# A change to a kernel

A Trainium2 kernel in raw Bass. Each change is traced through the code before it is run; then its result is given, and at the end why.

## The inputs

The reference program's inputs, by name, type and shape:

~~~text
dense_ctx: float32 [512, 16]
ids: int32 [512, 32]
tbl_0: float32 [125000, 64]
tbl_1: float32 [1000, 64]
tbl_2: float32 [12500, 64]
tbl_3: float32 [1000, 64]
tbl_4: float32 [1250, 64]
tbl_5: float32 [12500, 64]
tbl_6: float32 [12500, 64]
tbl_7: float32 [1000, 64]
tbl_8: float32 [12500, 64]
tbl_9: float32 [125000, 64]
tbl_10: float32 [1250, 64]
tbl_11: float32 [1250, 64]
tbl_12: float32 [12500, 64]
tbl_13: float32 [1250, 64]
tbl_14: float32 [1000, 64]
tbl_15: float32 [1000, 64]
tbl_16: float32 [1250, 64]
tbl_17: float32 [125000, 64]
tbl_18: float32 [12500, 64]
tbl_19: float32 [1000, 64]
tbl_20: float32 [1000, 64]
tbl_21: float32 [1250, 64]
tbl_22: float32 [1250, 64]
tbl_23: float32 [12500, 64]
tbl_24: float32 [12500, 64]
tbl_25: float32 [1250, 64]
tbl_26: float32 [1000, 64]
tbl_27: float32 [1000, 64]
tbl_28: float32 [1000, 64]
tbl_29: float32 [1000, 64]
tbl_30: float32 [1250, 64]
tbl_31: float32 [1000, 64]
W_top1: float32 [512, 512]
b_top1: float32 [512]
W_top2: float32 [512, 256]
b_top2: float32 [256]
W_top3: float32 [256, 1]
L0_rec_w: float32 [496, 64, 64]
~~~

## The kernel

This version passes the check below.

~~~python
from contextlib import ExitStack
import numpy as np
import concourse.bass as bass
from concourse import mybir
F32 = mybir.dt.float32
F32R = mybir.dt.float32r
I32 = mybir.dt.int32
U32 = mybir.dt.uint32
ALU = mybir.AluOpType
ACT = mybir.ActivationFunctionType
P = 128
FIELDS = 32
EMB = 64
BATCH = 512
BCH = BATCH // P
DENSE = 16
H1, H2 = 512, 256
N1, N2 = H1 // P, H2 // P
BLOCKS = []
for _x in range(1, FIELDS):
    _ms = list(range((_x + 1) // 2))
    if len(BLOCKS) % 2:
        _last = BLOCKS[-1][1]
        _ms.remove(_last)
        _ms.insert(0, _last)
    BLOCKS += [(_x, _m) for _m in _ms]
NB = len(BLOCKS)
QUADS = NB // 4
ZCH = QUADS // 16
CH = 16
WCH = NB // CH
WCOLS = CH * P
STEPS_PER_W = CH // 4
assert NB == 256 and ZCH * P == FIELDS * (FIELDS - 1) // 2 + DENSE
HALVED = 16
HB = BATCH // 2
PARTS = [(x, b, HB) for b in (0, HB) for x in range(HALVED)] + [(x, 0, BATCH) for x in range(HALVED, FIELDS)]
NP = len(PARTS)
NH = sum(x < HALVED for x, _ in BLOCKS)
STEPS = [(n, b, HB) for b in (0, HB) for n in range(0, NH, 4)] + [(n, 0, BATCH) for n in range(NH, NB, 4)]
assert NH == 64
def part_of(n, b):
    x = BLOCKS[n][0]
    return next(j for j, p in enumerate(PARTS) if p[:2] == (x, b))
FIRST, LAST = {}, {}
for _t, (_n, _b, _) in enumerate(STEPS):
    for _i in range(4):
        FIRST.setdefault(part_of(_n + _i, _b), _t)
        LAST[part_of(_n + _i, _b)] = _t
def splits(j):
    return sum(x > 0 for x, _, _ in PARTS[:j + 1])
def half(n):
    x, m = BLOCKS[n]
    return 2 * m + 1 == x
def z_row(n, r):
    q, c = divmod(n, 4)
    return (q // 16) * P + 32 * c + 2 * (q % 16) + r
ER = 10
XR = 4
RAWR = 3
WSR = 7
AHEAD = 2
L_AHEAD = 3
W_AFTER = [1, 3, 6]
H_START = 2
H_AHEAD = 2
L_DVE = 6
L_POOL_FROM = 33
PREP = {0: -1}
for _j in range(1, NP):
    PREP[_j] = max(-1, FIRST.get(_j, FIRST.get(_j + 1)) - AHEAD, LAST.get(_j - XR, -1), PREP[_j - 1])
    assert PREP[_j] < FIRST.get(_j, NB)
PREPS = {t: [j for j in range(NP) if PREP[j] == t] for t in range(-1, len(STEPS))}
W_FIRST = [min(t for t, s in enumerate(STEPS) if s[0] // CH == k) for k in range(WCH)]
W_LAST = [max(t for t, s in enumerate(STEPS) if s[0] // CH == k) for k in range(WCH)]
L_PIECES = {t: [] for t in range(-1, len(STEPS))}
for _i in range(STEPS_PER_W * (L_DVE - 1)):
    _k = 1 + _i // STEPS_PER_W
    L_PIECES[max(0, min(_i, W_FIRST[_k] - L_AHEAD))].append((_k, _i % STEPS_PER_W))
H_AT = [-1]
for _k in range(1, WCH):
    _t = min(t for t in L_PIECES if (_k, 0) in L_PIECES[t]) if _k < L_DVE else W_FIRST[_k] - 9
    H_AT.append(max(-1, _t - H_AHEAD, H_AT[-1], W_LAST[_k - WSR] + 1 if _k >= WSR else -1))
H_CHUNKS = {t: [k for k in range(WCH) if H_AT[k] == t] for t in range(-1, len(STEPS))}
Z_LAST = [max(t for t, s in enumerate(STEPS) if s[0] // 64 == c) for c in range(ZCH)]
L_POOL = {j: [] for j in range(NP)}
for _k in range(L_DVE, WCH):
    L_POOL[min(NP - 1, L_POOL_FROM + 2 * (_k - L_DVE))].append(_k)
def dlrm_tower(nc, tables, ids, w, dense, w1, b1, w2, b2, w3, ident, out):
    with ExitStack() as ctx:
        def sb(name, shape, dt=F32):
            return ctx.enter_context(nc.sbuf_tensor(name, shape, dt))
        def ps(name, shape):
            return ctx.enter_context(nc.psum_tensor(name, shape, F32))
        def sem(name):
            return ctx.enter_context(nc.semaphore(name))
        idx = sb("idx", [P, BCH, FIELDS], I32)
        identity = sb("identity", [P, P])
        emb = sb("emb", [P, ER, BCH, 2, EMB])
        eT = sb("eT", [P, FIELDS // 2, BATCH])
        xh = sb("xh", [P, XR, BATCH], F32R)
        xl = sb("xl", [P, XR, BATCH], F32R)
        raw = sb("raw", [P, RAWR, WCOLS])
        ws = sb("ws", [P, WSR, WCOLS], F32R)
        prod = sb("prod", [P, 2, 4, BATCH])
        select = sb("select", [P, 64])
        zT = sb("zT", [P, ZCH, BATCH])
        denseT = sb("denseT", [P, ZCH, BATCH])
        w1s = sb("w1s", [P, ZCH, H1])
        w2s = sb("w2s", [P, N1, H2])
        w3s = sb("w3s", [P, N2])
        b1s = sb("b1s", [P, N1])
        b2s = sb("b2s", [P, N2])
        h1 = prod[:, len(STEPS) % 2, :, :]
        h2 = sb("h2", [P, N2, BATCH])
        y = sb("y", [1, BATCH])
        pu = ps("pu", [P, 4, BATCH])
        pt = ps("pt", [P, 2, BATCH])
        pz = ps("pz", [P, 2, BATCH])
        s_idx = sem("idx_in")
        s_ident = sem("identity_in")
        s_emb = [sem(f"emb_in{j}") for j in range(NP)]
        s_raw = [sem(f"raw_in{i}") for i in range(RAWR)]
        s_dense = [sem(f"dense_in{c}") for c in range(ZCH)]
        s_mlp = sem("mlp_in")
        zeroed = sem("select_zeroed")
        selected = sem("select_ready")
        wh_ready = sem("w_high_ready")
        wl_dve = sem("w_low_by_vector")
        wl_pool = sem("w_low_by_gpsimd")
        e_twice = sem("e_twice")
        xt_ready = sem("transposed")
        xh_ready = sem("x_high_ready")
        et_ready = sem("eT_ready")
        xl_ready = sem("x_low_ready")
        u_ready = sem("u_ready")
        mult_done = sem("mult_done")
        sum_done = sem("sum_done")
        z_out = sem("z_in_sbuf")
        h1_ready = sem("h1_ready")
        h1_act = sem("h1_by_scalar")
        h1_dve = sem("h1_by_vector")
        h2_ready = sem("h2_ready")
        h2_act = sem("h2_by_scalar")
        h2_dve = sem("h2_by_vector")
        y_ready = sem("y_ready")
        y_out = sem("y_in_sbuf")
        stored = sem("stored")
        block = ctx.enter_context(nc.Block())
        def wl_wait(eng, k):
            if k < L_DVE:
                eng.wait_ge(wl_dve, k + 1)
            else:
                eng.wait_ge(wl_pool, k + 1 - L_DVE)
        def u_of(t, i):
            cols = STEPS[t][2]
            if cols == HB:
                return pu[:, (2 * t + i) % 4, :].rearrange("p (n b) -> p n b", n=2)
            return pu[:, 2 * i:2 * i + 2, :]
        def layer1(n):
            return pt[:, n, :] if n < 2 else pu[:, n, :]
        @block.sync
        def _(sp):
            sp.dma_start(idx[:], ids).then_inc(s_idx, 16)
            sp.dma_start(identity[:], ident).then_inc(s_ident, 16)
            for k in range(WCH):
                if 1 <= k <= RAWR:
                    sp.wait_ge(s_emb[W_AFTER[k - 1]], 16 * (HB // P))
                if k >= RAWR:
                    sp.wait_ge(wh_ready, k - RAWR + 1)
                    wl_wait(sp, k - RAWR)
                for h in range(2):
                    sp.dma_start(raw[EMB * h:EMB * (h + 1), k % RAWR, :],
                                 w[:, k * WCOLS:(k + 1) * WCOLS]).then_inc(s_raw[k % RAWR], 16)
                if k >= 4 and (k - 4) % 3 == 0 and (k - 4) // 3 < ZCH:
                    c = (k - 4) // 3
                    sp.dma_start(denseT[:, c, :], dense[:, c, :]).then_inc(s_dense[c], 16)
                if k >= WCH - ZCH:
                    c = k - (WCH - ZCH)
                    sp.dma_start(w1s[:, c, :], w1[:, c, :]).then_inc(s_mlp, 16)
            sp.dma_start(w2s[:], w2).then_inc(s_mlp, 16)
            sp.dma_start(w3s[:], w3).then_inc(s_mlp, 16)
            sp.dma_start(b1s[:], b1).then_inc(s_mlp, 16)
            sp.dma_start(b2s[:], b2).then_inc(s_mlp, 16)
            sp.wait_ge(y_out, 1)
            sp.dma_start(out, y[:]).then_inc(stored, 16)
            sp.wait_ge(stored, 16)
        def low_part(eng, k, a, b):
            high = ws[EMB:P, k % WSR, a:b]
            return eng.tensor_tensor(high, raw[EMB:P, k % RAWR, a:b], high.bitcast(F32), ALU.subtract)
        @block.gpsimd
        def _(pool):
            pool.wait_ge(s_idx, 16)
            landed = 0
            for j, (x, b, n) in enumerate(PARTS):
                if j >= ER:
                    pool.wait_ge(xt_ready, j - ER + 1)
                for c in range(b // P, (b + n) // P):
                    nc.gpsimd.indirect_dma_start(
                        out=emb[:, j % ER, c - b // P, 0, :], out_offset=None, in_=tables[x],
                        in_offset=bass.IndirectOffsetOnAxis(ap=idx[:, c, x:x + 1].bitcast(U32), axis=0),
                    ).then_inc(s_emb[j], 16)
                if L_POOL[j]:
                    for i in range(landed, j + 1):
                        pool.wait_ge(s_emb[i], 16 * (PARTS[i][2] // P))
                    landed = j + 1
                for k in L_POOL[j]:
                    pool.wait_ge(wh_ready, k + 1)
                    low_part(nc.gpsimd, k, 0, WCOLS).then_inc(wl_pool, 1)
                if L_POOL[j] and j < NP - 1:
                    pool.wait_ge(wl_pool, L_POOL[j][-1] - L_DVE + 1)
        @block.scalar
        def _(act):
            def split_w(k):
                act.wait_ge(s_raw[k % RAWR], 32 * (k // RAWR + 1))
                if k >= WSR:
                    act.wait_ge(u_ready, 2 * (W_LAST[k - WSR] + 1))
                nc.scalar.copy(ws[:, k % WSR, :], raw[:, k % RAWR, :]).then_inc(wh_ready, 1)
            def twice(j):
                n = PARTS[j][2] // P
                act.wait_ge(s_emb[j], 16 * n)
                nc.scalar.copy(emb[:, j % ER, 0:n, 1, :], emb[:, j % ER, 0:n, 0, :]).then_inc(e_twice, 1)
            def prepare(j):
                x, b, n = PARTS[j]
                act.wait_ge(xt_ready, j + 1)
                if x > 0:
                    if LAST.get(j - XR, -1) >= 0:
                        act.wait_ge(u_ready, 2 * (LAST[j - XR] + 1))
                    nc.scalar.copy(xh[:, j % XR, 0:n], pt[:, j % 2, 0:n]).then_inc(xh_ready, 1)
                h = slice(EMB * (x % 2), EMB * (x % 2) + EMB)
                nc.scalar.copy(eT[h, x // 2, b:b + n], pt[h, j % 2, 0:n]).then_inc(et_ready, 1)
            for t in range(-1, len(STEPS)):
                for k in H_CHUNKS[t]:
                    if t >= 0 or k == 0:
                        split_w(k)
                for j in PREPS[t]:
                    twice(j)
                    prepare(j)
                    if j == H_START:
                        for k in H_CHUNKS[-1][1:]:
                            split_w(k)
            act.wait_ge(s_mlp, (ZCH + 4) * 16)
            for n in range(0, N1, 2):
                act.wait_ge(h1_ready, n + 1)
                nc.scalar.activation(h1[:, n, :], layer1(n), ACT.Relu, bias=b1s[:, n:n + 1]).then_inc(h1_act, 1)
            for n in range(0, N2, 2):
                act.wait_ge(h2_ready, n + 1)
                nc.scalar.activation(h2[:, n, :], pu[:, n, :], ACT.Relu, bias=b2s[:, n:n + 1]).then_inc(h2_act, 1)
            act.wait_ge(y_ready, 1)
            nc.scalar.copy(y[:], pz[0:1, 0, :]).then_inc(y_out, 1)
        @block.vector
        def _(dve):
            nc.vector.memset(select[:], 0.0).then_inc(zeroed, 1)
            dve.wait_ge(zeroed, 1)
            nc.vector.memset(select[0:EMB, 30:31], 1.0).then_inc(selected, 1)
            nc.vector.memset(select[EMB:P, 31:32], 1.0).then_inc(selected, 1)
            def split_w(k, part, parts):
                dve.wait_ge(wh_ready, k + 1)
                n = WCOLS // parts
                i = low_part(nc.vector, k, part * n, (part + 1) * n)
                if part == parts - 1:
                    i.then_inc(wl_dve, 1)
            def prepare(j):
                n = PARTS[j][2]
                dve.wait_ge(xh_ready, splits(j))
                dve.wait_ge(et_ready, j + 1)
                nc.vector.tensor_tensor(xl[:, j % XR, 0:n], pt[:, j % 2, 0:n], xh[:, j % XR, 0:n].bitcast(F32),
                                        ALU.subtract).then_inc(xl_ready, 1)
            def multiply(t, i):
                n, b, cols = STEPS[t]
                n, pair = n + 2 * i, 2 * t + i
                (xa, ma), (xb, mb) = BLOCKS[n], BLOCKS[n + 1]
                dve.wait_ge(u_ready, pair + 1)
                dve.wait_ge(et_ready, part_of(n + 1, b) + 1)
                if t >= 2:
                    dve.wait_ge(sum_done, t - 1)
                if ma == mb:
                    e = eT[:, ma:ma + 1, b:b + cols].broadcast_to([P, 2, cols])
                else:
                    e = eT[:, ma:mb + 1:mb - ma, b:b + cols]
                nc.vector.tensor_tensor(prod[:, t % 2, 2 * i:2 * i + 2, 0:cols], u_of(t, i), e,
                                        ALU.mult).then_inc(mult_done, 1)
            def z_rows(c):
                dve.wait_ge(s_dense[c], 16)
                dve.wait_ge(sum_done, Z_LAST[c] + 1)
                nc.vector.tensor_tensor(zT[:, c, :], pz[:, c % 2, :], denseT[:, c, :],
                                        ALU.add).then_inc(z_out, 1)
            for j in PREPS[-1]:
                if j == 1:
                    split_w(0, 0, 1)
                if PARTS[j][0] > 0:
                    prepare(j)
            for t in range(len(STEPS)):
                multiply(t, 0)
                multiply(t, 1)
                for j in PREPS[t]:
                    if PARTS[j][0] > 0:
                        prepare(j)
                for k, i in L_PIECES[t]:
                    split_w(k, i, STEPS_PER_W)
                for c in range(ZCH - 1):
                    if t == Z_LAST[c] + 2:
                        z_rows(c)
            z_rows(ZCH - 1)
            for n in range(1, N1, 2):
                dve.wait_ge(h1_ready, n + 1)
                nc.vector.tensor_scalar(h1[:, n, :], layer1(n), b1s[:, n:n + 1], 0.0, ALU.add,
                                        ALU.max).then_inc(h1_dve, 1)
            for n in range(1, N2, 2):
                dve.wait_ge(h2_ready, n + 1)
                nc.vector.tensor_scalar(h2[:, n, :], pu[:, n, :], b2s[:, n:n + 1], 0.0, ALU.add,
                                        ALU.max).then_inc(h2_dve, 1)
        @block.tensor
        def _(pe):
            def transpose(j):
                pe.wait_ge(e_twice, j + 1)
                if j >= 2:
                    pe.wait_ge(et_ready, j - 1)
                    if splits(j - 2):
                        pe.wait_ge(xl_ready, splits(j - 2))
                for c in range(PARTS[j][2] // P):
                    i = nc.tensor.transpose(pt[:, j % 2, c * P:(c + 1) * P],
                                            emb[:, j % ER, c, :, :].rearrange("p t i -> p (t i)"), identity[:])
                i.then_inc(xt_ready, 1)
            def products(t):
                n0, b, cols = STEPS[t]
                if t in W_FIRST:
                    pe.wait_ge(wh_ready, n0 // CH + 1)
                    wl_wait(pe, n0 // CH)
                for i in range(2):
                    free = 2 * t + i + 1 - (4 if cols == HB else 2)
                    if free > 0:
                        pe.wait_ge(mult_done, free)
                    for a in range(2):
                        n = n0 + 2 * i + a
                        j = part_of(n, b)
                        if FIRST[j] == t:
                            pe.wait_ge(xh_ready, splits(j))
                            pe.wait_ge(xl_ready, splits(j))
                        k, at = n // CH, n % CH * P
                        weights = ws[:, k % WSR, at:at + P]
                        u = u_of(t, i)[:, a, :]
                        nc.tensor.matmul(u, weights, xh[:, j % XR, 0:cols], start=True, stop=False)
                        mm = nc.tensor.matmul(u, weights, xl[:, j % XR, 0:cols], start=False, stop=True)
                    mm.then_inc(u_ready, 1)
            def sums(t):
                n0, b, cols = STEPS[t]
                c, s = divmod(n0 // 4, 16)
                pe.wait_ge(mult_done, 2 * t + 2)
                if s == 0 and c >= 2:
                    pe.wait_ge(z_out, c - 1)
                for a in range(4):
                    k = EMB if half(n0 + a) else P
                    i = nc.tensor.matmul(pz[32 * a:32 * a + 32, c % 2, b:b + cols],
                                         select[0:k, 30 - 2 * s:62 - 2 * s],
                                         prod[0:k, t % 2, a, 0:cols], start=(s == 0), stop=(s == 15))
                i.then_inc(sum_done, 1)
            pe.wait_ge(s_ident, 16)
            pe.wait_ge(selected, 2)
            for j in PREPS[-1]:
                transpose(j)
            for t in range(len(STEPS)):
                products(t)
                for j in PREPS[t]:
                    transpose(j)
                if t >= 1:
                    sums(t - 1)
            def first_layer(n, chunks):
                for c in chunks:
                    i = nc.tensor.matmul(layer1(n), w1s[:, c, n * P:(n + 1) * P], zT[:, c, :],
                                         start=(c == 0), stop=(c == ZCH - 1))
                if c == ZCH - 1:
                    i.then_inc(h1_ready, 1)
            pe.wait_ge(s_mlp, (ZCH + 4) * 16)
            pe.wait_ge(z_out, ZCH - 1)
            pe.wait_ge(et_ready, NP)
            pe.wait_ge(xl_ready, splits(NP - 1))
            first_layer(0, range(ZCH - 1))
            first_layer(1, range(ZCH - 1))
            sums(len(STEPS) - 1)
            first_layer(2, range(ZCH - 1))
            pe.wait_ge(z_out, ZCH)
            for n in range(3):
                first_layer(n, [ZCH - 1])
            first_layer(3, range(ZCH))
            for c in range(N1):
                pe.wait_ge(h1_dve if c % 2 else h1_act, c // 2 + 1)
                for n in range(N2):
                    i = nc.tensor.matmul(pu[:, n, :], w2s[:, c, n * P:(n + 1) * P], h1[:, c, :],
                                         start=(c == 0), stop=(c == N1 - 1))
                    if c == N1 - 1:
                        i.then_inc(h2_ready, 1)
            for c in range(N2):
                pe.wait_ge(h2_dve if c % 2 else h2_act, c // 2 + 1)
                i = nc.tensor.matmul(pz[0:1, 0, :], w3s[:, c:c + 1], h2[:, c, :],
                                     start=(c == 0), stop=(c == N2 - 1))
            i.then_inc(y_ready, 1)
def kernel(**inputs):
    import concourse.bacc as bacc
    from concourse.bass_utils import run_bass_kernel_spmd
    w = np.asarray(inputs["L0_rec_w"])
    pair = {}
    for i in range(FIELDS - 1):
        for j in range(i + 1, FIELDS):
            pair[i, j] = len(pair)
    order = [pair[2 * m + (0 if half(n) else r), x] for n, (x, m) in enumerate(BLOCKS) for r in range(2)]
    w_blocks = np.ascontiguousarray(w[order].transpose(2, 0, 1).reshape(EMB, NB * P))
    rows = np.zeros(ZCH * P, np.int64)
    dense_rows = []
    for n, (x, m) in enumerate(BLOCKS):
        rows[z_row(n, 0)] = pair[2 * m, x]
        if half(n):
            rows[z_row(n, 1)] = len(pair) + len(dense_rows)
            dense_rows.append(z_row(n, 1))
        else:
            rows[z_row(n, 1)] = pair[2 * m + 1, x]
    w1 = np.asarray(inputs["W_top1"])[rows].reshape(ZCH, P, H1).transpose(1, 0, 2)
    dense = np.zeros((ZCH * P, BATCH), np.float32)
    dense[dense_rows] = np.asarray(inputs["dense_ctx"]).T
    dense = dense.reshape(ZCH, P, BATCH).transpose(1, 0, 2)
    arrays = {
        "ids": np.asarray(inputs["ids"]).reshape(BCH, P, FIELDS).transpose(1, 0, 2),
        "w": w_blocks,
        "dense": dense,
        "w1": w1,
        "b1": np.asarray(inputs["b_top1"]).reshape(N1, P).T,
        "w2": np.asarray(inputs["W_top2"]).reshape(N1, P, H2).transpose(1, 0, 2),
        "b2": np.asarray(inputs["b_top2"]).reshape(N2, P).T,
        "w3": np.asarray(inputs["W_top3"]).reshape(N2, P).T,
        "ident": np.eye(P, dtype=np.float32),
    }
    for f in range(FIELDS):
        arrays[f"tbl_{f}"] = np.asarray(inputs[f"tbl_{f}"])
    arrays = {f"in_{k}": np.ascontiguousarray(v) for k, v in arrays.items()}
    nc = bacc.Bacc("TRN2", target_bir_lowering=False, num_devices=1)
    aps = {k[3:]: nc.dram_tensor(k, v.shape, mybir.dt.from_np(v.dtype), kind="ExternalInput").ap()
           for k, v in arrays.items()}
    out = nc.dram_tensor("out_y", (BATCH, 1), F32, kind="ExternalOutput").ap()
    dlrm_tower(nc, [aps[f"tbl_{f}"] for f in range(FIELDS)], aps["ids"], aps["w"], aps["dense"],
               aps["w1"], aps["b1"], aps["w2"], aps["b2"], aps["w3"], aps["ident"],
               out.rearrange("b o -> o b"))
    r = run_bass_kernel_spmd(nc, [arrays], core_ids=[0])
    return r.results[0]["out_y"]
~~~

## The check

Each version is built for the chip and then run in the instruction-level simulator with its race detector on. The run must end, and the outputs must be finite and agree with the reference within bounds. A version can fail by a data race, a semaphore race, a deadlock, NaN or inf, wrong values, a read of memory that it has not written, or a refusal by the build. The simulator fills memory that was never written with NaN and refuses most reads of bytes that still belong to an earlier tile. The race detector takes semaphore waits and drains, with what follows from them, as order. Queue order serves between TensorE's matmuls and transposes, except in the row-tile case below; on another engine it does not order a compute instruction's write after an earlier compute instruction's read, whatever the distance. It also counts as data races, when nothing orders them, two engines on one PSUM bank and 32-partition quadrant, reads included; two matmuls from different row tiles of one tiling mode into one bank and quadrant; and two Pool instructions in which different Q7 cores both read or both write the same 16 partitions, the cores being counted from each operand's start partition. A wait on an engine's compute instruction covers its earlier compute instructions. Most reads of SBUF or PSUM bytes last written under another tensor's name are refused, padding included.

## Change 1, to the kernel above

~~~diff
--- before.py
+++ after.py
@@ -3,7 +3,6 @@
 import concourse.bass as bass
 from concourse import mybir
 F32 = mybir.dt.float32
-F32R = mybir.dt.float32r
 I32 = mybir.dt.int32
 U32 = mybir.dt.uint32
 ALU = mybir.AluOpType
@@ -16,76 +15,45 @@
 DENSE = 16
 H1, H2 = 512, 256
 N1, N2 = H1 // P, H2 // P
-BLOCKS = []
-for _x in range(1, FIELDS):
-    _ms = list(range((_x + 1) // 2))
-    if len(BLOCKS) % 2:
-        _last = BLOCKS[-1][1]
-        _ms.remove(_last)
-        _ms.insert(0, _last)
-    BLOCKS += [(_x, _m) for _m in _ms]
-NB = len(BLOCKS)
-QUADS = NB // 4
-ZCH = QUADS // 16
-CH = 16
-WCH = NB // CH
-WCOLS = CH * P
-STEPS_PER_W = CH // 4
-assert NB == 256 and ZCH * P == FIELDS * (FIELDS - 1) // 2 + DENSE
-HALVED = 16
-HB = BATCH // 2
-PARTS = [(x, b, HB) for b in (0, HB) for x in range(HALVED)] + [(x, 0, BATCH) for x in range(HALVED, FIELDS)]
-NP = len(PARTS)
-NH = sum(x < HALVED for x, _ in BLOCKS)
-STEPS = [(n, b, HB) for b in (0, HB) for n in range(0, NH, 4)] + [(n, 0, BATCH) for n in range(NH, NB, 4)]
-assert NH == 64
-def part_of(n, b):
-    x = BLOCKS[n][0]
-    return next(j for j, p in enumerate(PARTS) if p[:2] == (x, b))
-FIRST, LAST = {}, {}
-for _t, (_n, _b, _) in enumerate(STEPS):
-    for _i in range(4):
-        FIRST.setdefault(part_of(_n + _i, _b), _t)
-        LAST[part_of(_n + _i, _b)] = _t
-def splits(j):
-    return sum(x > 0 for x, _, _ in PARTS[:j + 1])
-def half(n):
-    x, m = BLOCKS[n]
-    return 2 * m + 1 == x
-def z_row(n, r):
-    q, c = divmod(n, 4)
-    return (q // 16) * P + 32 * c + 2 * (q % 16) + r
-ER = 10
-XR = 4
-RAWR = 3
-WSR = 7
-AHEAD = 2
-L_AHEAD = 3
-W_AFTER = [1, 3, 6]
-H_START = 2
-H_AHEAD = 2
-L_DVE = 6
-L_POOL_FROM = 33
-PREP = {0: -1}
-for _j in range(1, NP):
-    PREP[_j] = max(-1, FIRST.get(_j, FIRST.get(_j + 1)) - AHEAD, LAST.get(_j - XR, -1), PREP[_j - 1])
-    assert PREP[_j] < FIRST.get(_j, NB)
-PREPS = {t: [j for j in range(NP) if PREP[j] == t] for t in range(-1, len(STEPS))}
-W_FIRST = [min(t for t, s in enumerate(STEPS) if s[0] // CH == k) for k in range(WCH)]
-W_LAST = [max(t for t, s in enumerate(STEPS) if s[0] // CH == k) for k in range(WCH)]
-L_PIECES = {t: [] for t in range(-1, len(STEPS))}
-for _i in range(STEPS_PER_W * (L_DVE - 1)):
-    _k = 1 + _i // STEPS_PER_W
-    L_PIECES[max(0, min(_i, W_FIRST[_k] - L_AHEAD))].append((_k, _i % STEPS_PER_W))
-H_AT = [-1]
-for _k in range(1, WCH):
-    _t = min(t for t in L_PIECES if (_k, 0) in L_PIECES[t]) if _k < L_DVE else W_FIRST[_k] - 9
-    H_AT.append(max(-1, _t - H_AHEAD, H_AT[-1], W_LAST[_k - WSR] + 1 if _k >= WSR else -1))
-H_CHUNKS = {t: [k for k in range(WCH) if H_AT[k] == t] for t in range(-1, len(STEPS))}
-Z_LAST = [max(t for t, s in enumerate(STEPS) if s[0] // 64 == c) for c in range(ZCH)]
-L_POOL = {j: [] for j in range(NP)}
-for _k in range(L_DVE, WCH):
-    L_POOL[min(NP - 1, L_POOL_FROM + 2 * (_k - L_DVE))].append(_k)
+KP = FIELDS // 2
+QUADS = []
+for _k in range(KP):
+    QUADS += [(_k, _m, False) for _m in range(0, _k - 1, 2)]
+    if _k % 2:
+        QUADS.append((_k, _k - 1, True))
+NQ = len(QUADS)
+ZCH = NQ // 16
+HALVES = 2
+HB = BATCH // HALVES
+HC = HB // P
+STEPS = [(h, s) for h in range(HALVES) for s in range(NQ)]
+NS = len(STEPS)
+NG = HALVES * KP
+assert NQ == 64 and ZCH * P == FIELDS * (FIELDS - 1) // 2 + DENSE
+def blocks(s):
+    k, m, last = QUADS[s]
+    out = [(0, 0, (2 * m, 2 * k), (2 * m + 1, 2 * k)), (1, 0, (2 * m, 2 * k + 1), (2 * m + 1, 2 * k + 1))]
+    if last:
+        return out + [(0, 1, None, (2 * k, 2 * k + 1)), (1, 1, (2 * m, 2 * m + 1), None)]
+    return out + [(0, 1, (2 * m + 2, 2 * k), (2 * m + 3, 2 * k)),
+                  (1, 1, (2 * m + 2, 2 * k + 1), (2 * m + 3, 2 * k + 1))]
+def z_row(s, bank, slot, r):
+    return (s // 16) * P + 32 * (2 * bank + slot) + 2 * (s % 16) + r
+UR = 3
+PR = 4
+WCH = 16
+WQ = NQ // WCH
+W_EARLY = 3
+def mults(t):
+    return sum(2 if QUADS[s][2] else 1 for _, s in STEPS[:t + 1])
+FIRST = {}
+for _t, (_h, _s) in enumerate(STEPS):
+    for _k in {QUADS[_s][0], QUADS[_s][1]}:
+        FIRST.setdefault(_h * KP + _k, _t)
+TURN = {}
+for _g in range(NG):
+    TURN[_g] = max(-1, FIRST[_g] - (1 if _g <= KP // 2 else 2), TURN.get(_g - 1, -1))
+TURNS = {t: [g for g in range(NG) if TURN[g] == t] for t in range(-1, NS)}
 def dlrm_tower(nc, tables, ids, w, dense, w1, b1, w2, b2, w3, ident, out):
     with ExitStack() as ctx:
         def sb(name, shape, dt=F32):
@@ -96,13 +64,10 @@
             return ctx.enter_context(nc.semaphore(name))
         idx = sb("idx", [P, BCH, FIELDS], I32)
         identity = sb("identity", [P, P])
-        emb = sb("emb", [P, ER, BCH, 2, EMB])
-        eT = sb("eT", [P, FIELDS // 2, BATCH])
-        xh = sb("xh", [P, XR, BATCH], F32R)
-        xl = sb("xl", [P, XR, BATCH], F32R)
-        raw = sb("raw", [P, RAWR, WCOLS])
-        ws = sb("ws", [P, WSR, WCOLS], F32R)
-        prod = sb("prod", [P, 2, 4, BATCH])
+        emb = sb("emb", [P, BCH, FIELDS, EMB])
+        eT = sb("eT", [P, KP, BATCH])
+        ws = sb("ws", [P, 2 * NQ, P])
+        prod = sb("prod", [P, PR, 2, 2, HB])
         select = sb("select", [P, 64])
         zT = sb("zT", [P, ZCH, BATCH])
         denseT = sb("denseT", [P, ZCH, BATCH])
@@ -111,290 +76,227 @@
         w3s = sb("w3s", [P, N2])
         b1s = sb("b1s", [P, N1])
         b2s = sb("b2s", [P, N2])
-        h1 = prod[:, len(STEPS) % 2, :, :]
-        h2 = sb("h2", [P, N2, BATCH])
+        h1 = sb("h1", [P, N1, HB])
+        h2 = sb("h2", [P, N2, HB])
         y = sb("y", [1, BATCH])
-        pu = ps("pu", [P, 4, BATCH])
-        pt = ps("pt", [P, 2, BATCH])
-        pz = ps("pz", [P, 2, BATCH])
+        pu = ps("pu", [P, UR, 2, 2, HB])
+        pt = ps("pt", [P, 2, HB])
+        pz = ps("pz", [P, 2, HB])
         s_idx = sem("idx_in")
         s_ident = sem("identity_in")
-        s_emb = [sem(f"emb_in{j}") for j in range(NP)]
-        s_raw = [sem(f"raw_in{i}") for i in range(RAWR)]
-        s_dense = [sem(f"dense_in{c}") for c in range(ZCH)]
+        s_emb = [sem(f"emb_in{g}") for g in range(NG)]
+        s_w = [sem(f"w_in{i}") for i in range(WCH)]
+        s_dense = sem("dense_in")
         s_mlp = sem("mlp_in")
         zeroed = sem("select_zeroed")
         selected = sem("select_ready")
-        wh_ready = sem("w_high_ready")
-        wl_dve = sem("w_low_by_vector")
-        wl_pool = sem("w_low_by_gpsimd")
-        e_twice = sem("e_twice")
         xt_ready = sem("transposed")
-        xh_ready = sem("x_high_ready")
         et_ready = sem("eT_ready")
-        xl_ready = sem("x_low_ready")
         u_ready = sem("u_ready")
         mult_done = sem("mult_done")
         sum_done = sem("sum_done")
         z_out = sem("z_in_sbuf")
         h1_ready = sem("h1_ready")
-        h1_act = sem("h1_by_scalar")
-        h1_dve = sem("h1_by_vector")
+        h1_act = sem("h1_in_sbuf")
         h2_ready = sem("h2_ready")
-        h2_act = sem("h2_by_scalar")
-        h2_dve = sem("h2_by_vector")
+        h2_act = sem("h2_in_sbuf")
         y_ready = sem("y_ready")
         y_out = sem("y_in_sbuf")
         stored = sem("stored")
         block = ctx.enter_context(nc.Block())
-        def wl_wait(eng, k):
-            if k < L_DVE:
-                eng.wait_ge(wl_dve, k + 1)
-            else:
-                eng.wait_ge(wl_pool, k + 1 - L_DVE)
-        def u_of(t, i):
-            cols = STEPS[t][2]
-            if cols == HB:
-                return pu[:, (2 * t + i) % 4, :].rearrange("p (n b) -> p n b", n=2)
-            return pu[:, 2 * i:2 * i + 2, :]
-        def layer1(n):
-            return pt[:, n, :] if n < 2 else pu[:, n, :]
+        def l1_out(h, n):
+            if h == 0 or n < 2:
+                return pt[:, n % 2, :]
+            return pu[:, NS % UR, n - 2, 0, :]
+        def l2_out(h, n):
+            if h == 0:
+                return pt[:, n % 2, :]
+            return pu[:, (NS + 1) % UR, n, 0, :]
+        def l3_out(h):
+            return pt[0:1, 0, :] if h == 0 else pz[0:1, 0, :]
         @block.sync
         def _(sp):
             sp.dma_start(idx[:], ids).then_inc(s_idx, 16)
             sp.dma_start(identity[:], ident).then_inc(s_ident, 16)
-            for k in range(WCH):
-                if 1 <= k <= RAWR:
-                    sp.wait_ge(s_emb[W_AFTER[k - 1]], 16 * (HB // P))
-                if k >= RAWR:
-                    sp.wait_ge(wh_ready, k - RAWR + 1)
-                    wl_wait(sp, k - RAWR)
-                for h in range(2):
-                    sp.dma_start(raw[EMB * h:EMB * (h + 1), k % RAWR, :],
-                                 w[:, k * WCOLS:(k + 1) * WCOLS]).then_inc(s_raw[k % RAWR], 16)
-                if k >= 4 and (k - 4) % 3 == 0 and (k - 4) // 3 < ZCH:
-                    c = (k - 4) // 3
-                    sp.dma_start(denseT[:, c, :], dense[:, c, :]).then_inc(s_dense[c], 16)
-                if k >= WCH - ZCH:
-                    c = k - (WCH - ZCH)
-                    sp.dma_start(w1s[:, c, :], w1[:, c, :]).then_inc(s_mlp, 16)
+            for i in range(WCH):
+                if i >= W_EARLY:
+                    sp.wait_ge(s_emb[i - W_EARLY], 16 * 2 * HC)
+                sp.dma_start(ws[:, 2 * WQ * i:2 * WQ * (i + 1), :], w[:, 2 * WQ * i:2 * WQ * (i + 1), :]
+                             ).then_inc(s_w[i], 16)
+                if i == 5:
+                    sp.dma_start(denseT[:], dense).then_inc(s_dense, 16)
+            sp.dma_start(w1s[:], w1).then_inc(s_mlp, 16)
             sp.dma_start(w2s[:], w2).then_inc(s_mlp, 16)
             sp.dma_start(w3s[:], w3).then_inc(s_mlp, 16)
             sp.dma_start(b1s[:], b1).then_inc(s_mlp, 16)
             sp.dma_start(b2s[:], b2).then_inc(s_mlp, 16)
-            sp.wait_ge(y_out, 1)
+            sp.wait_ge(y_out, 2)
             sp.dma_start(out, y[:]).then_inc(stored, 16)
             sp.wait_ge(stored, 16)
-        def low_part(eng, k, a, b):
-            high = ws[EMB:P, k % WSR, a:b]
-            return eng.tensor_tensor(high, raw[EMB:P, k % RAWR, a:b], high.bitcast(F32), ALU.subtract)
         @block.gpsimd
         def _(pool):
             pool.wait_ge(s_idx, 16)
-            landed = 0
-            for j, (x, b, n) in enumerate(PARTS):
-                if j >= ER:
-                    pool.wait_ge(xt_ready, j - ER + 1)
-                for c in range(b // P, (b + n) // P):
-                    nc.gpsimd.indirect_dma_start(
-                        out=emb[:, j % ER, c - b // P, 0, :], out_offset=None, in_=tables[x],
-                        in_offset=bass.IndirectOffsetOnAxis(ap=idx[:, c, x:x + 1].bitcast(U32), axis=0),
-                    ).then_inc(s_emb[j], 16)
-                if L_POOL[j]:
-                    for i in range(landed, j + 1):
-                        pool.wait_ge(s_emb[i], 16 * (PARTS[i][2] // P))
-                    landed = j + 1
-                for k in L_POOL[j]:
-                    pool.wait_ge(wh_ready, k + 1)
-                    low_part(nc.gpsimd, k, 0, WCOLS).then_inc(wl_pool, 1)
-                if L_POOL[j] and j < NP - 1:
-                    pool.wait_ge(wl_pool, L_POOL[j][-1] - L_DVE + 1)
+            for g in range(NG):
+                h, k = divmod(g, KP)
+                for x in (2 * k, 2 * k + 1):
+                    for c in range(h * HC, (h + 1) * HC):
+                        nc.gpsimd.indirect_dma_start(
+                            out=emb[:, c, x, :], out_offset=None, in_=tables[x],
+                            in_offset=bass.IndirectOffsetOnAxis(ap=idx[:, c, x:x + 1].bitcast(U32), axis=0),
+                        ).then_inc(s_emb[g], 16)
         @block.scalar
         def _(act):
-            def split_w(k):
-                act.wait_ge(s_raw[k % RAWR], 32 * (k // RAWR + 1))
-                if k >= WSR:
-                    act.wait_ge(u_ready, 2 * (W_LAST[k - WSR] + 1))
-                nc.scalar.copy(ws[:, k % WSR, :], raw[:, k % RAWR, :]).then_inc(wh_ready, 1)
-            def twice(j):
-                n = PARTS[j][2] // P
-                act.wait_ge(s_emb[j], 16 * n)
-                nc.scalar.copy(emb[:, j % ER, 0:n, 1, :], emb[:, j % ER, 0:n, 0, :]).then_inc(e_twice, 1)
-            def prepare(j):
-                x, b, n = PARTS[j]
-                act.wait_ge(xt_ready, j + 1)
-                if x > 0:
-                    if LAST.get(j - XR, -1) >= 0:
-                        act.wait_ge(u_ready, 2 * (LAST[j - XR] + 1))
-                    nc.scalar.copy(xh[:, j % XR, 0:n], pt[:, j % 2, 0:n]).then_inc(xh_ready, 1)
-                h = slice(EMB * (x % 2), EMB * (x % 2) + EMB)
-                nc.scalar.copy(eT[h, x // 2, b:b + n], pt[h, j % 2, 0:n]).then_inc(et_ready, 1)
-            for t in range(-1, len(STEPS)):
-                for k in H_CHUNKS[t]:
-                    if t >= 0 or k == 0:
-                        split_w(k)
-                for j in PREPS[t]:
-                    twice(j)
-                    prepare(j)
-                    if j == H_START:
-                        for k in H_CHUNKS[-1][1:]:
-                            split_w(k)
-            act.wait_ge(s_mlp, (ZCH + 4) * 16)
-            for n in range(0, N1, 2):
-                act.wait_ge(h1_ready, n + 1)
-                nc.scalar.activation(h1[:, n, :], layer1(n), ACT.Relu, bias=b1s[:, n:n + 1]).then_inc(h1_act, 1)
-            for n in range(0, N2, 2):
-                act.wait_ge(h2_ready, n + 1)
-                nc.scalar.activation(h2[:, n, :], pu[:, n, :], ACT.Relu, bias=b2s[:, n:n + 1]).then_inc(h2_act, 1)
-            act.wait_ge(y_ready, 1)
-            nc.scalar.copy(y[:], pz[0:1, 0, :]).then_inc(y_out, 1)
+            for g in range(NG):
+                h, k = divmod(g, KP)
+                act.wait_ge(xt_ready, g + 1)
+                nc.scalar.copy(eT[:, k, h * HB:(h + 1) * HB], pt[:, g % 2, :]).then_inc(et_ready, 1)
+            act.wait_ge(s_mlp, 16 * 5)
+            for h in range(HALVES):
+                for n in range(N1):
+                    act.wait_ge(h1_ready, h * N1 + n + 1)
+                    if h and n == 0:
+                        act.wait_ge(h2_ready, N2)
+                    nc.scalar.activation(h1[:, n, :], l1_out(h, n), ACT.Relu, bias=b1s[:, n:n + 1]).then_inc(h1_act, 1)
+                for n in range(N2):
+                    act.wait_ge(h2_ready, h * N2 + n + 1)
+                    if h and n == 0:
+                        act.wait_ge(y_ready, 1)
+                    nc.scalar.activation(h2[:, n, :], l2_out(h, n), ACT.Relu, bias=b2s[:, n:n + 1]).then_inc(h2_act, 1)
+                act.wait_ge(y_ready, h + 1)
+                nc.scalar.copy(y[:, h * HB:(h + 1) * HB], l3_out(h)).then_inc(y_out, 1)
         @block.vector
         def _(dve):
             nc.vector.memset(select[:], 0.0).then_inc(zeroed, 1)
             dve.wait_ge(zeroed, 1)
             nc.vector.memset(select[0:EMB, 30:31], 1.0).then_inc(selected, 1)
             nc.vector.memset(select[EMB:P, 31:32], 1.0).then_inc(selected, 1)
-            def split_w(k, part, parts):
-                dve.wait_ge(wh_ready, k + 1)
-                n = WCOLS // parts
-                i = low_part(nc.vector, k, part * n, (part + 1) * n)
-                if part == parts - 1:
-                    i.then_inc(wl_dve, 1)
-            def prepare(j):
-                n = PARTS[j][2]
-                dve.wait_ge(xh_ready, splits(j))
-                dve.wait_ge(et_ready, j + 1)
-                nc.vector.tensor_tensor(xl[:, j % XR, 0:n], pt[:, j % 2, 0:n], xh[:, j % XR, 0:n].bitcast(F32),
-                                        ALU.subtract).then_inc(xl_ready, 1)
-            def multiply(t, i):
-                n, b, cols = STEPS[t]
-                n, pair = n + 2 * i, 2 * t + i
-                (xa, ma), (xb, mb) = BLOCKS[n], BLOCKS[n + 1]
-                dve.wait_ge(u_ready, pair + 1)
-                dve.wait_ge(et_ready, part_of(n + 1, b) + 1)
-                if t >= 2:
-                    dve.wait_ge(sum_done, t - 1)
-                if ma == mb:
-                    e = eT[:, ma:ma + 1, b:b + cols].broadcast_to([P, 2, cols])
+            def multiply(t):
+                h, s = STEPS[t]
+                k, m, last = QUADS[s]
+                b = slice(h * HB, (h + 1) * HB)
+                dve.wait_ge(u_ready, t + 1)
+                dve.wait_ge(et_ready, h * KP + k + 1)
+                if t >= PR:
+                    dve.wait_ge(sum_done, t - PR + 1)
+                if last:
+                    nc.vector.tensor_tensor(prod[:, t % PR, 0, :, :], pu[:, t % UR, 0, :, :], eT[:, m:m + 2, b],
+                                            ALU.mult).then_inc(mult_done, 1)
+                    nc.vector.tensor_tensor(prod[:, t % PR, 1, :, :], pu[:, t % UR, 1, :, :],
+                                            eT[:, m:m + 1, b].broadcast_to([P, 2, HB]),
+                                            ALU.mult).then_inc(mult_done, 1)
                 else:
-                    e = eT[:, ma:mb + 1:mb - ma, b:b + cols]
-                nc.vector.tensor_tensor(prod[:, t % 2, 2 * i:2 * i + 2, 0:cols], u_of(t, i), e,
-                                        ALU.mult).then_inc(mult_done, 1)
-            def z_rows(c):
-                dve.wait_ge(s_dense[c], 16)
-                dve.wait_ge(sum_done, Z_LAST[c] + 1)
-                nc.vector.tensor_tensor(zT[:, c, :], pz[:, c % 2, :], denseT[:, c, :],
-                                        ALU.add).then_inc(z_out, 1)
-            for j in PREPS[-1]:
-                if j == 1:
-                    split_w(0, 0, 1)
-                if PARTS[j][0] > 0:
-                    prepare(j)
-            for t in range(len(STEPS)):
-                multiply(t, 0)
-                multiply(t, 1)
-                for j in PREPS[t]:
-                    if PARTS[j][0] > 0:
-                        prepare(j)
-                for k, i in L_PIECES[t]:
-                    split_w(k, i, STEPS_PER_W)
-                for c in range(ZCH - 1):
-                    if t == Z_LAST[c] + 2:
-                        z_rows(c)
-            z_rows(ZCH - 1)
-            for n in range(1, N1, 2):
-                dve.wait_ge(h1_ready, n + 1)
-                nc.vector.tensor_scalar(h1[:, n, :], layer1(n), b1s[:, n:n + 1], 0.0, ALU.add,
-                                        ALU.max).then_inc(h1_dve, 1)
-            for n in range(1, N2, 2):
-                dve.wait_ge(h2_ready, n + 1)
-                nc.vector.tensor_scalar(h2[:, n, :], pu[:, n, :], b2s[:, n:n + 1], 0.0, ALU.add,
-                                        ALU.max).then_inc(h2_dve, 1)
+                    e = eT[:, m:m + 2, b].rearrange("p (o s) b -> p o s b", o=1).broadcast_to([P, 2, 2, HB])
+                    nc.vector.tensor_tensor(prod[:, t % PR, :, :, :], pu[:, t % UR, :, :, :], e,
+                                            ALU.mult).then_inc(mult_done, 1)
+            def z_rows(h, c):
+                i = h * ZCH + c
+                b = slice(h * HB, (h + 1) * HB)
+                dve.wait_ge(s_dense, 16)
+                dve.wait_ge(sum_done, h * NQ + 16 * c + 16)
+                nc.vector.tensor_tensor(zT[:, c, b], pz[:, i % 2, :], denseT[:, c, b], ALU.add).then_inc(z_out, 1)
+            for t in range(NS):
+                multiply(t)
+                if t >= 20 and t % 16 == 4:
+                    z_rows(*divmod(t // 16 - 1, ZCH))
+            z_rows(HALVES - 1, ZCH - 1)
         @block.tensor
         def _(pe):
-            def transpose(j):
-                pe.wait_ge(e_twice, j + 1)
-                if j >= 2:
-                    pe.wait_ge(et_ready, j - 1)
-                    if splits(j - 2):
-                        pe.wait_ge(xl_ready, splits(j - 2))
-                for c in range(PARTS[j][2] // P):
-                    i = nc.tensor.transpose(pt[:, j % 2, c * P:(c + 1) * P],
-                                            emb[:, j % ER, c, :, :].rearrange("p t i -> p (t i)"), identity[:])
+            def transpose(g):
+                h, k = divmod(g, KP)
+                pe.wait_ge(s_emb[g], 16 * 2 * HC)
+                if g >= 2:
+                    pe.wait_ge(et_ready, g - 1)
+                for c in range(HC):
+                    i = nc.tensor.transpose(pt[:, g % 2, c * P:(c + 1) * P],
+                                            emb[:, h * HC + c, 2 * k:2 * k + 2, :].rearrange("p f e -> p (f e)"),
+                                            identity[:])
                 i.then_inc(xt_ready, 1)
             def products(t):
-                n0, b, cols = STEPS[t]
-                if t in W_FIRST:
-                    pe.wait_ge(wh_ready, n0 // CH + 1)
-                    wl_wait(pe, n0 // CH)
-                for i in range(2):
-                    free = 2 * t + i + 1 - (4 if cols == HB else 2)
-                    if free > 0:
-                        pe.wait_ge(mult_done, free)
-                    for a in range(2):
-                        n = n0 + 2 * i + a
-                        j = part_of(n, b)
-                        if FIRST[j] == t:
-                            pe.wait_ge(xh_ready, splits(j))
-                            pe.wait_ge(xl_ready, splits(j))
-                        k, at = n // CH, n % CH * P
-                        weights = ws[:, k % WSR, at:at + P]
-                        u = u_of(t, i)[:, a, :]
-                        nc.tensor.matmul(u, weights, xh[:, j % XR, 0:cols], start=True, stop=False)
-                        mm = nc.tensor.matmul(u, weights, xl[:, j % XR, 0:cols], start=False, stop=True)
-                    mm.then_inc(u_ready, 1)
+                h, s = STEPS[t]
+                k, m, last = QUADS[s]
+                b = slice(h * HB, (h + 1) * HB)
+                if h == 0 and s % WQ == 0:
+                    pe.wait_ge(s_w[s // WQ], 16)
+                if FIRST[h * KP + k] == t:
+                    pe.wait_ge(et_ready, h * KP + k + 1)
+                if t >= UR:
+                    pe.wait_ge(mult_done, mults(t - UR))
+                for slot in range(2):
+                    for bank in range(2):
+                        e = (k if bank == 0 else m) if last and slot else k
+                        rows = slice(EMB * bank, EMB * (bank + 1))
+                        i = nc.tensor.matmul(pu[:, t % UR, bank, slot, :], ws[rows, 2 * s + slot, :], eT[rows, e, b],
+                                             start=True, stop=True)
+                i.then_inc(u_ready, 1)
             def sums(t):
-                n0, b, cols = STEPS[t]
-                c, s = divmod(n0 // 4, 16)
-                pe.wait_ge(mult_done, 2 * t + 2)
-                if s == 0 and c >= 2:
-                    pe.wait_ge(z_out, c - 1)
-                for a in range(4):
-                    k = EMB if half(n0 + a) else P
-                    i = nc.tensor.matmul(pz[32 * a:32 * a + 32, c % 2, b:b + cols],
-                                         select[0:k, 30 - 2 * s:62 - 2 * s],
-                                         prod[0:k, t % 2, a, 0:cols], start=(s == 0), stop=(s == 15))
+                h, s = STEPS[t]
+                zi, q = h * ZCH + s // 16, s % 16
+                pe.wait_ge(mult_done, mults(t))
+                if q == 0 and zi >= 2:
+                    pe.wait_ge(z_out, zi - 1)
+                for bank in range(2):
+                    for slot in range(2):
+                        a = 2 * bank + slot
+                        i = nc.tensor.matmul(pz[32 * a:32 * a + 32, zi % 2, :], select[:, 30 - 2 * q:62 - 2 * q],
+                                             prod[:, t % PR, bank, slot, :], start=(q == 0), stop=(q == 15))
                 i.then_inc(sum_done, 1)
-            pe.wait_ge(s_ident, 16)
-            pe.wait_ge(selected, 2)
-            for j in PREPS[-1]:
-                transpose(j)
-            for t in range(len(STEPS)):
-                products(t)
-                for j in PREPS[t]:
-                    transpose(j)
-                if t >= 1:
-                    sums(t - 1)
-            def first_layer(n, chunks):
+            def layer1(h, n, chunks):
                 for c in chunks:
-                    i = nc.tensor.matmul(layer1(n), w1s[:, c, n * P:(n + 1) * P], zT[:, c, :],
+                    i = nc.tensor.matmul(l1_out(h, n), w1s[:, c, n * P:(n + 1) * P], zT[:, c, h * HB:(h + 1) * HB],
                                          start=(c == 0), stop=(c == ZCH - 1))
                 if c == ZCH - 1:
                     i.then_inc(h1_ready, 1)
-            pe.wait_ge(s_mlp, (ZCH + 4) * 16)
-            pe.wait_ge(z_out, ZCH - 1)
-            pe.wait_ge(et_ready, NP)
-            pe.wait_ge(xl_ready, splits(NP - 1))
-            first_layer(0, range(ZCH - 1))
-            first_layer(1, range(ZCH - 1))
-            sums(len(STEPS) - 1)
-            first_layer(2, range(ZCH - 1))
-            pe.wait_ge(z_out, ZCH)
-            for n in range(3):
-                first_layer(n, [ZCH - 1])
-            first_layer(3, range(ZCH))
-            for c in range(N1):
-                pe.wait_ge(h1_dve if c % 2 else h1_act, c // 2 + 1)
-                for n in range(N2):
-                    i = nc.tensor.matmul(pu[:, n, :], w2s[:, c, n * P:(n + 1) * P], h1[:, c, :],
+            def layer2(h, n):
+                for c in range(N1):
+                    pe.wait_ge(h1_act, h * N1 + c + 1)
+                    i = nc.tensor.matmul(l2_out(h, n), w2s[:, c, n * P:(n + 1) * P], h1[:, c, :],
                                          start=(c == 0), stop=(c == N1 - 1))
-                    if c == N1 - 1:
-                        i.then_inc(h2_ready, 1)
-            for c in range(N2):
-                pe.wait_ge(h2_dve if c % 2 else h2_act, c // 2 + 1)
-                i = nc.tensor.matmul(pz[0:1, 0, :], w3s[:, c:c + 1], h2[:, c, :],
-                                     start=(c == 0), stop=(c == N2 - 1))
-            i.then_inc(y_ready, 1)
+                i.then_inc(h2_ready, 1)
+            def layer3(h):
+                for c in range(N2):
+                    pe.wait_ge(h2_act, h * N2 + c + 1)
+                    i = nc.tensor.matmul(l3_out(h), w3s[:, c:c + 1], h2[:, c, :], start=(c == 0), stop=(c == N2 - 1))
+                i.then_inc(y_ready, 1)
+            pe.wait_ge(s_ident, 16)
+            pe.wait_ge(selected, 2)
+            for g in TURNS[-1]:
+                transpose(g)
+            mlp_at = TURN[NG - 1] + 2
+            for t in range(NS):
+                products(t)
+                for g in TURNS[t]:
+                    transpose(g)
+                if t % 2 and t >= 3:
+                    sums(t - 3)
+                    sums(t - 2)
+                n = t - mlp_at
+                if n == 0:
+                    pe.wait_ge(s_mlp, 16 * 5)
+                    pe.wait_ge(z_out, ZCH)
+                    pe.wait_ge(et_ready, NG)
+                if 0 <= n < N1:
+                    if n >= 2:
+                        pe.wait_ge(h1_act, n - 1)
+                    layer1(0, n, range(ZCH))
+                elif N1 <= n < N1 + N2:
+                    pe.wait_ge(h1_act, n - 1)
+                    layer2(0, n - N1)
+                elif n == N1 + N2:
+                    pe.wait_ge(h2_act, 1)
+                    layer3(0)
+            sums(NS - 2)
+            pe.wait_ge(z_out, HALVES * ZCH - 1)
+            pe.wait_ge(mult_done, mults(NS - 1))
+            pe.wait_ge(y_out, 1)
+            for n in range(N1):
+                layer1(1, n, range(ZCH - 1))
+            sums(NS - 1)
+            pe.wait_ge(z_out, HALVES * ZCH)
+            for n in range(N1):
+                layer1(1, n, [ZCH - 1])
+            for n in range(N2):
+                layer2(1, n)
+            layer3(1)
 def kernel(**inputs):
     import concourse.bacc as bacc
     from concourse.bass_utils import run_bass_kernel_spmd
@@ -403,17 +305,22 @@
     for i in range(FIELDS - 1):
         for j in range(i + 1, FIELDS):
             pair[i, j] = len(pair)
-    order = [pair[2 * m + (0 if half(n) else r), x] for n, (x, m) in enumerate(BLOCKS) for r in range(2)]
-    w_blocks = np.ascontiguousarray(w[order].transpose(2, 0, 1).reshape(EMB, NB * P))
+    w_blocks = np.zeros((P, 2 * NQ, P), np.float32)
     rows = np.zeros(ZCH * P, np.int64)
     dense_rows = []
-    for n, (x, m) in enumerate(BLOCKS):
-        rows[z_row(n, 0)] = pair[2 * m, x]
-        if half(n):
-            rows[z_row(n, 1)] = len(pair) + len(dense_rows)
-            dense_rows.append(z_row(n, 1))
-        else:
-            rows[z_row(n, 1)] = pair[2 * m + 1, x]
+    for s in range(NQ):
+        k, m, last = QUADS[s]
+        for bank, slot, *halves in blocks(s):
+            for r, fields in enumerate(halves):
+                if fields is None:
+                    rows[z_row(s, bank, slot, r)] = len(pair) + len(dense_rows)
+                    dense_rows.append(z_row(s, bank, slot, r))
+                    continue
+                block = w[pair[fields]]
+                if not (last and slot and bank == 0):
+                    block = block.T
+                w_blocks[EMB * bank:EMB * (bank + 1), 2 * s + slot, EMB * r:EMB * (r + 1)] = block
+                rows[z_row(s, bank, slot, r)] = pair[fields]
     w1 = np.asarray(inputs["W_top1"])[rows].reshape(ZCH, P, H1).transpose(1, 0, 2)
     dense = np.zeros((ZCH * P, BATCH), np.float32)
     dense[dense_rows] = np.asarray(inputs["dense_ctx"]).T
~~~

### Trace

1. Hunks in order.
- Constants: the float32r split goes. `HB = BATCH // HALVES` is 256, `HC` 2, `NQ` 64, `NS` 128, `NG` 32, `UR` 3, `PR` 4.
- SBUF: `emb` holds all fields, `ws` all weights, `eT` is [P,16,512], `prod` [P,4,2,2,256], `h1`/`h2` are separate.
- PSUM: `pu` [P,3,2,2,256], `pt` [P,2,256], `pz` [P,2,256].
- Semaphores: split and doubling semaphores go; `s_w[i]`, one `s_dense`, and `h1_act`/`h2_act` for all layers.
- Sync: 16 weight loads without ring reuse. Pool: gathers only.
- Scalar: one copy per transposed pair, then the MLP per half. Vector: one or two multiplies per step, plus `z_rows(h, c)`.
- TensorE: K=64 products, 32-partition sums, MLP for half 0 inside the loop, half 1 at the end.
- Host: block layout follows `blocks(s)`.

2. Space. SBUF per partition in KiB: `ws` 64, `emb` 32, `eT` 32, `prod` 16, `zT` 8, `denseT` 8, `w1s` 8, `w2s` 4, `h1` 4, `h2` 2, `y` 2, small ones under 2. About 182, well below 208. PSUM: `pu` is 3*2*2*256*4 = 12 KiB, six banks; `pt` is 2*256*4 = 2048 bytes, one bank; `pz` the same. Eight banks in total, so it fits exactly. The consequence is that the two slots of `pt` are halves of one bank, and likewise those of `pz`.

3. Schedule by hand. k=1 gives (1,0,True), k=2 gives (2,0,False), k=3 gives two quads, and so on; the count before k=15 is 56, and k=15 adds 8, making 64. `FIRST[0]` = `FIRST[1]` = 0, so `TURNS[-1]` is [0, 1]; `FIRST[2]` = 1, so TURN[2] is 0. `FIRST[31]` = 120, TURN[31] = 118, `mlp_at` = 120.

4. Sync and gather counts. Each `s_emb[g]` takes two fields times two chunks, 4 increments of 16, and the readers wait for `16 * 2 * HC` = 64, the full total. `s_w[i]` gets one DMA and a wait of 16. `s_mlp` gets five DMAs and every wait is 80. No partial count is relied on, and no gather slot is reused. This place is sound.

5. Do two row tiles of the products meet in one bank? `rows = slice(EMB * bank, ...)` puts rows 0-63 into `pu[:, t % UR, 0, ...]` and rows 64-127 into `pu[:, t % UR, 1, ...]`. Each index pair (t%3, bank) spans 2*256*4 = 2048 bytes, a bank of its own. Row tile 0 and row tile 64 therefore never share a bank within a step. Step t+3 reuses the same row tile per bank. The vector read of step t-3 is complete by `pe.wait_ge(mult_done, mults(t - UR))`. Slots 0 and 1 of a bank both use `start=True, stop=True`, so clearing bits costs nothing.

6. Operand legality of the multiply. `e` is [P,2,2,256] with steps 0, 512 and 1: three free dimensions, as the three 3-D patterns allow. Only one input is in PSUM. The last-quad case splits into two instructions and `mults` counts two. Before multiply, `et_ready` reaches h*16+k+1, covering m and m+1, since m+1 <= k. Closed.

7. `pt` between TensorE and ScalarE. transpose(g) writes `pt[:, g % 2, ...]` over all 128 partitions and waits only `pe.wait_ge(et_ready, g - 1)`, that is, the copies of pairs 0 to g-2. ScalarE copies pair g-1 from `pt[:, g % 2, :]` in its own index, once `act.wait_ge(xt_ready, g + 1)` holds. Does anything order copy g-1 against transpose g? For g=1 there is no `et_ready` wait at all: transpose(1) waits only `s_emb[1]` = 64. Copy 0 waits `xt_ready` = 1, which transpose 0 supplies. Copy 0 reads bytes 0-1023 of the bank while transpose 1 writes bytes 1024-2047 of the same bank, all four quadrants. Neither waits for the other. The Trainium skill's PSUM page says that a TensorE write and a ScalarE read in one bank and quadrant collide even at disjoint columns. The check counts this as a data race.

8. A later trip. transpose(2) runs after products(0), which waits `et_ready` >= 2 because `FIRST[1] == 0`, so that trip is ordered by chance. g=16 and 17 both have turn 62: transpose(17) waits `et_ready` >= 16, which does not cover copy 16. The pair is again unordered. So the race does not hang on the first pair alone.

9. `pz` between TensorE and VectorE. `z_rows(0, 0)` comes after multiply(20), waits `sum_done` 16, and reads `pz[:, 0, :]`. sums(18), issued at t=21, waits `mult_done` for step 18 and writes `pz[:, 1, :]` in the same bank; sums 16 and 17, at t=19, do likewise. The `z_out` wait at zi=1 is absent because of `zi >= 2`. The read and those writes are unordered: a second bank conflict.

10. MLP half 0. `l1_out(0, n)` alternates `pt` halves; layer1(0,1) at t=121 waits on nothing about the activation of n=0, which reads the same bank. That is the same kind of conflict again.

11. MLP half 1 values. `layer1(1, 0, range(3))` accumulates in `pt[:, 0, :]` without closing. `layer1(1, 1, range(3))` then issues `start=(c == 0)` into `pt[:, 1, :]`. By the PSUM page, such a matmul clears the written-bits of the whole 2 KiB bank in the quadrants it touches. Afterwards `layer1(1, 0, [3])` with `start=False` finds its bits clear and overwrites, losing chunks 0 to 2 of hidden block 0. Blocks 2 and 3 sit in separate banks of `pu`. On a chip this would be finite wrong output for the second half, but it comes at the end of the run.

12. Progress. At n==0 (t=120) TensorE needs `z_out` 4, and `z_rows(0, 3)` follows multiply(68), long past. `et_ready` 32 follows turn 118. n=6 falls at t=126, inside 128 steps. `sums(NS - 2)` raises `sum_done` to 127, `z_out` 7 needs 112, and the final z_rows needs 128, which `sums(NS - 1)` supplies without waiting for `z_out` 8. No cycle appears.

13. Weighing. The bank conflict of step 7 is fixed by the semaphores alone and sits at the first two transposes, before any MLP arithmetic. The lost partial sums of step 11 are also real but come much later. The forecast is a data race on the single `pt` bank, with `pz` following.

Verdict before the run: it fails with a data race (chance of passing: 3 in 100).

### Result

The version failed with a data race.

~~~text
PsumBankConflict: PSUM bank conflict (core 0): PE WRITE(pt) and the earlier Activation READ(pt) both use PSUM bank 6, partitions 0-31, and nothing orders them: the earlier instruction is Activation instruction #1 and engine PE is only synchronized with Activation instructions through #0.
Prior Instruction I-482 : ACT TensorCopy wait:S[transposed]>=1 out=[dt.float32@eT_set:[[8192, 128], [1, 256]]] in=[dt.float32@pt_set:[[512, 128], [1, 256]]]  update:S[eT_ready]++1
Current Instruction I-1138 :  PE Matmult wait:S[emb_in1]>=64 out=[dt.float32@pt_set+256:[[512, 128], [1, 128]]] in=[dt.float32@identity_set:[[128, 128], [1, 128]], dt.float32@emb_set+128:[[8192, 128], [1, 128]]] start_tensor_calc=True stop_tensor_calc=True is_transpose=True tile_size=(128, 128) tile_position=(0, 0) 
~~~

## Trying a fix

Step 7 found it: `Activation instruction #1`, copy 0, reads `pt` in bank 6 while `transpose(1)`, waiting only for `emb_in1`, writes `pt_set+256`. `UR = 3` takes six banks, squeezing `pt` and `pz` to one each. Two full banks apiece also cure steps 9, 10 and 11.

~~~diff
--- before.py
+++ after.py
@@ -40,5 +40,5 @@
 def z_row(s, bank, slot, r):
     return (s // 16) * P + 32 * (2 * bank + slot) + 2 * (s % 16) + r
-UR = 3
+UR = 2
 PR = 4
 WCH = 16
@@ -81,6 +81,6 @@
         y = sb("y", [1, BATCH])
         pu = ps("pu", [P, UR, 2, 2, HB])
-        pt = ps("pt", [P, 2, HB])
-        pz = ps("pz", [P, 2, HB])
+        pt = ps("pt", [P, 2, BATCH])[:, :, 0:HB]
+        pz = ps("pz", [P, 2, BATCH])[:, :, 0:HB]
         s_idx = sem("idx_in")
         s_ident = sem("identity_in")
~~~

PSUM becomes 4 + 2 + 2 banks, exactly eight. The waits for copy g-2, `z_out` and `h1_act` then protect whole banks, and half 1's open sums no longer clear each other's bits. With `UR = 2`, `products(t)` waits for step t-2, whose multiply needs only earlier sums, so no cycle appears. The final layers use `pu` sets 0 and 1 after every multiply. The remaining risk is an untested value or slicing fault behind the race. Chance of passing: 89 in 100.

The patched version passed the check.

The run confirms that `UR = 2` and two full banks each for `pt` and `pz` satisfy the check (not run on a chip). The patch cures the fault: the existing waits now separate whole banks. It gives up the third set of `pu`, so products can run at most two steps ahead of the multiplies instead of three, and half of each `pt` and `pz` bank lies unused. No run tested the `pz` line or the final layers alone.

## Why change 1 failed

The deciding rule comes from the check and the PSUM page: conflicts go by bank and quadrant, not by address. In the old kernel the wait `pe.wait_ge(et_ready, j - 1)`, with `xl_ready`, was enough, because a slot of `pt` was `BATCH` wide, 2048 bytes, a bank each. The page reports error 1004 and mostly wrong read data for such overlaps at disjoint columns, so a chip is exposed whenever the two overlap (not run).

The trace in hindsight. Step 7 decided it, with the exact pair; step 2 supplied the shared bank. Step 9 is false in part: sums 16 and 17 are ordered before the `pz` read, because `multiply(20)`, ahead of `z_rows(0, 0)` on VectorE, waits for `sum_done` 17 and for `u_ready` 21, which TensorE raises after both; sums(18) is left unordered. The conflict of step 9 with sums(18), and those of steps 10 and 11, were never reached by a run of their own, but the code supports them. The patched version has none of the three: the two slots of `pz` and of `pt` lie in different banks, and half 1's four open groups stand in two banks of `pt` and two of `pu`, so no start clears another's bits.

To carry over. When a double-buffered PSUM tensor's slots shrink from a full 2 KiB bank to half of one, recheck every wait that let one engine fill a slot while another drained its neighbour, and every accumulation group left open beside another start.
